# A change to a kernel

A Trainium2 kernel in raw Bass. Each change is traced through the code before it is run; then its result is given, and at the end why.

## The reference

~~~python
import numpy as np
import jax
import jax.numpy as jnp
def _softmax(x, axis=-1):
    return jax.nn.softmax(x, axis=axis)
def _gelu(x):
    return jax.nn.gelu(x, approximate=True)
def _silu(x):
    return jax.nn.silu(x)
def _sigmoid(x):
    return jax.nn.sigmoid(x)
def _layernorm(x, axis=-1, eps=1e-05):
    m = jnp.mean(x, axis=axis, keepdims=True)
    v = jnp.var(x, axis=axis, keepdims=True)
    return (x - m) / jnp.sqrt(v + eps)
def _scatter_add(tgt, idx, src, axis=0):
    return tgt.at[idx].add(src)
def _segment_sum(src, seg, n):
    return jax.ops.segment_sum(src, seg, n)
kernel_name = 'mk_adj_preln_d2_adj_r2_2010b6'
def setup_inputs(seed: int=0):
    np.random.seed(seed)
    _w = jnp.asarray
    def _rec_inputs():
        import jax
        import jax.numpy as jnp
        _gk = jax.random.key(seed)
        x = -0.000929 + 1 * jax.random.normal(jax.random.fold_in(_gk, 1), (8192, 64), jnp.float32)
        _a = jax.random.bernoulli(jax.random.fold_in(_gk, 2), 0.000244141, (8192, 8192))
        _a = jnp.logical_or(_a, jnp.swapaxes(_a, -1, -2))
        _a = jnp.logical_or(_a, jnp.eye(8192, dtype=bool))
        _af = _a.astype(jnp.float32)
        _af = _af * jax.random.uniform(jax.random.fold_in(_gk, 3), (8192, 8192), jnp.float32, 0.05, 1)
        adj = _af
        return (x, adj)
    x, adj = _rec_inputs()
    def _L0_gnn_setup():
        import jax, jax.numpy as jnp
        import numpy as np
        P_DROP = 0.1
        key = jax.random.key(seed)
        k1, k2, k3 = jax.random.split(key, 3)
        N, D = (8192, 64)
        x = jax.random.normal(k1, (N, D), dtype=jnp.float32)
        adj = jax.random.uniform(k2, (N, N), dtype=jnp.float32)
        u = jax.random.uniform(k3, (N, D), dtype=jnp.float32)
        return {'x': x, 'adj': adj, 'u': u}
    _L0_gnn_all = _L0_gnn_setup()
    _L0_gnn_in = {k: v for k, v in _L0_gnn_all.items() if k in ('u',)}
    del _L0_gnn_all
    def _L1_gnn_setup():
        import jax, jax.numpy as jnp
        import numpy as np
        N = 8192
        F_IN = 64
        F_OUT = 64
        key = jax.random.key(seed)
        k1, k2, k3 = jax.random.split(key, 3)
        inp = jax.random.normal(k1, (N, F_IN), dtype=jnp.float32)
        adj = jax.random.uniform(k2, (N, N), dtype=jnp.float32)
        limit = np.sqrt(6.0 / (F_IN + F_OUT)).astype(np.float32)
        W = jax.random.uniform(k3, (F_IN, F_OUT), dtype=jnp.float32, minval=-limit, maxval=limit)
        b = jnp.zeros((F_OUT,), dtype=jnp.float32)
        return {'input': inp, 'adj': adj, 'W': W, 'b': b}
    _L1_gnn_all = _L1_gnn_setup()
    _L1_gnn_in = {k: v for k, v in _L1_gnn_all.items() if k in ('W', 'b')}
    del _L1_gnn_all
    return {'x': x, 'adj': adj, 'L0_gnn_u': _L0_gnn_in['u'], 'L1_gnn_W': _L1_gnn_in['W'], 'L1_gnn_b': _L1_gnn_in['b']}
def reference(x, adj, L0_gnn_u, L1_gnn_W, L1_gnn_b):
    import jax
    import jax.numpy as jnp
    def _L0_gnn_ref(x, adj, u):
        import jax, jax.numpy as jnp
        import numpy as np
        P_DROP = 0.1
        keep = (u >= P_DROP).astype(x.dtype)
        x_drop = x * keep / (1.0 - P_DROP)
        return jnp.matmul(adj, x_drop)
    def _L1_gnn_ref(input, adj, W, b):
        import jax, jax.numpy as jnp
        import numpy as np
        N = 8192
        F_IN = 64
        F_OUT = 64
        h = input @ W
        out = adj @ h + b
        return out
    h = jnp.maximum(_layernorm(x, axis=-1), 0.0)
    x = x + _L0_gnn_ref(h, adj, L0_gnn_u)
    h = jnp.maximum(_layernorm(x, axis=-1), 0.0)
    x = x + _L1_gnn_ref(h, adj, L1_gnn_W, L1_gnn_b)
    return x
_drawn_inputs = setup_inputs
def setup_inputs(seed=0):
    import zlib
    import numpy as np
    out = dict(_drawn_inputs(seed))
    spreads = {'L1_gnn_b': (0.0, 0.1)}
    factors = {}
    for name, (base, spread) in spreads.items():
        noise = np.random.default_rng([zlib.crc32(name.encode()), seed]).standard_normal(out[name].shape)
        drawn = base * np.exp(spread * noise) if base else spread * noise
        out[name] = jnp.asarray(drawn.astype(out[name].dtype))
    for name, factor in factors.items():
        out[name] = (out[name] * factor).astype(out[name].dtype)
    return out
~~~

## The kernel

This version passes the check below. Parts that the changes do not touch are left out, as marked.

~~~python
import concourse.bass as bass
from concourse import mybir
from contextlib import ExitStack
P = 128
N = 8192
D = 64
BLK = 512
BLOCKS = N // BLK
TILES = BLK // P
HALVES = 2
HALF_BLK = BLK // HALVES
# ... lines 12 to 24 stand in the diff
BOTH_NODES = 2
TERMS = [(1, BOTH_NODES, A11_B11, True), (1, 1, S2_T2, True), (1, 1, S3_T3, True),
         (2, BOTH_NODES, A11_B11, True), (2, BOTH_NODES, S1_T1, True), (2, BOTH_NODES, S2_T2, True),
         (2, BOTH_NODES, S4_B22, False)]
# ... lines 29 to 31 left out
class Load:
    def __init__(self, kind, i, k):
        self.kind, self.i, self.k = kind, i, k
        self.size = 0.5 if kind == "top" and i == 0 else 1.0
        self.first = self.until = None
    def offset(self, i):
        return i % 2 * HALF_TILES * BLK if self.kind == "top" and self.i else 0
class Item:
    def __init__(self, kind, operands, k, row=None, unit=None, tiles=range(TILES)):
        self.kind, self.operands, self.k, self.row, self.unit, self.tiles = kind, operands, k, row, unit, tiles
        self.steps = 2 if kind == "one" else 3.5 if kind == "seven" else len(tiles)
        self.needs = k + 2 if tiles.stop == TILES or k else 1
# ... lines 44 to 186 stand in the diff
        for load in t.loads():
            if load.first is None:
                load.first = n
                loads.append(load)
            load.until = n
    sevens = [t for t in items if t.kind == "seven"]
    loads.sort(key=lambda load: load.first - (SEVEN_LOAD if items[load.first].kind == "seven" else 0))
    free, holder, count = [-1] * SLOTS, [None] * SLOTS, [0] * SLOTS
    for n, load in enumerate(loads):
        load.slot = min(range(SLOTS), key=lambda q: free[q])
        assert free[load.slot] < min(later.first for later in loads[n:]), "a block needs a slot that is still held"
        count[load.slot] += 1
        load.before, load.arrived = holder[load.slot], 16 * count[load.slot]
        holder[load.slot], free[load.slot] = load, load.until
    released = -1
# ... lines 202 to 210 stand in the diff
    for n, t in enumerate(items):
        if t.unit is not None:
            for half in range(2):
                if t.kind in ("one", "seven") or (t.kind == "both" and half != t.row % 2) \
                        or (t.kind == "mix" and half == 1):
                    unit_items[t.unit][half].append(n)
# ... lines 217 to 228 stand in the diff
        elif t.kind == "ahead":
            t.sum = Sum(t.row // 2, t.row % 2, n)
            t.sum.ahead = t.row
            sums.append(t.sum)
        elif t.kind in ("both", "seven"):
            if (t.row, t.kind) not in row_sum:
                row_sum[t.row, t.kind] = Sum(t.row // 2, t.row % 2, n)
                row_sum[t.row, t.kind].seven = t.row if t.kind == "seven" else None
                sums.append(row_sum[t.row, t.kind])
# ... lines 238 to 255 stand in the diff
    q_before = None
# ... lines 257 to 278 stand in the diff
    END = len(items)
    assert sorted(ahead_done) == list(range(1, BLOCKS))
    last = items[-1]
    assert last.kind == "pair" and last.sum.first == last.sum.last == END - 1 and finals[-1] == last.sum.p
# ... lines 283 to 290 left out
    def unit_tiles(m):
        tiles = width(m) // P
        at = tile_of(row_of(m), m * HALF_TILES if m < HALVES else 0)
# ... lines 294 to 296 left out
    with ExitStack() as ctx:
# ... lines 298 to 305 left out
        w_twice = sb("w_twice", [P, D + 1])
        bias = w_twice[:, D:D + 1]
        eps = sb("eps", [P, 2])
        quarters = sb("quarters", [P, QUARTERS, TILES // 2, HALF_BLK])
        mixed = sb("mixed", [P, SEVEN_SETS, 4, TILES // 2, D])
# ... lines 311 to 317 stand in the diff
        row_sums = ctx.enter_context(nc.psum_tensor("row_sums", [P, 2, BLK], f32))
        banks = ctx.enter_context(nc.psum_tensor("banks", [P, SUM_BANKS + SEVEN_BANKS, BLK], f32))
        centred = [banks[:, n, :] for n in range(SUM_BANKS + SEVEN_BANKS)] + [row_sums[:, 1, :]]
        centred = [bank.rearrange("p (t d) -> p t d", d=D) for bank in centred]
        block_arrived = [sem(f"block_arrived{n}") for n in range(SLOTS)]
        x_arrived = [sem(f"x_arrived{n}") for n in range(len(PARTS))]
        u_arrived = [sem(f"u_arrived{n}") for n in range(len(PARTS))]
        weights_arrived = sem("weights_arrived")
# ... lines 326 to 335 left out
        used = sem("used")
# ... lines 337 to 341 left out
        seven_mixed = sem("seven_mixed")
# ... lines 343 to 345 left out
        sum_added = sem("sum_added")
# ... lines 347 to 374 left out
        def _(sp):
            for n, (p0, p1) in enumerate(PARTS):
                t = slice(2 * p0 * TILES, 2 * p1 * TILES)
                sp.dma_start(x1[:, p0:p1, :], x[:, p0:p1, :]).then_inc(x_arrived[n], 16)
                sp.dma_start(u_sb[:, t, :], u[:, t, :]).then_inc(u_arrived[n], 16)
            for load in loads:
                if load.before is not None:
                    sp.wait_ge(used, load.before.until + 1)
# ... lines 383 to 388 left out
                elif load.kind == "top":
                    to, of = blocks[:, slot, :], adj[(2 * i + k) * BLOCKS, :, :]
                elif i == 0:
                    to = blocks[:, slot, :].rearrange("p (h c) -> p h c", h=HALVES)
                    of = adj[0:BLOCKS].rearrange("(h a) p (b c) -> a b p h c", h=HALVES, b=2)[k // 2, k % 2]
                else:
                    to, of = blocks[:, slot, :], adj[i * BLOCKS + k, :, :]
                sp.dma_start(to, of).then_inc(block_arrived[slot], 16)
# ... lines 397 to 400 left out
            for part in range(2):
                sp.wait_ge(finished_taken, PAIRS + part)
                sp.dma_start(out[:, last.sum.p, nodes_of(part)], x1[:, last.sum.p, nodes_of(part)])\
                    .then_inc(stored, 16)
            sp.wait_ge(stored, 16 * (PAIRS + 1))
        @block.gpsimd
# ... lines 407 to 414 stand in the diff
                half = centring[(1 - n) * D:(2 - n) * D, n * D:(n + 1) * D]
                nc.gpsimd.memset(half, -1.0 / D).then_inc(centring_made, 1)
            for n in range(2):
# ... lines 418 to 422 left out
        def _(act):
# ... lines 424 to 426 left out
                    .then_inc(x_squared, 1)
            def deviation_x(p):
                t = pair_tiles(p)
# ... lines 430 to 435 stand in the diff
            for p in range(PAIRS):
                squares_x(p)
                deviation_x(p)
            for m in range(UNITS):
                s = row_of(m)
                tiles = width(m) // P
# ... lines 442 to 449 left out
                if m == 0:
                    act.wait_ge(weights_arrived, 32)
# ... lines 452 to 456 left out
        def _(dve):
            def sum_squares_x(p):
                t = pair_tiles(p)
                dve.wait_ge(x_squared, p + 1)
                nc.vector.tensor_reduce(square[:, t], features[:, t, D:2 * D], AX.X, ALU.add).then_inc(x_summed, 1)
# ... lines 462 to 481 left out
            def unit_of_layer_1(m):
                s, tiles = row_of(m), width(m) // P
                shape = [P, tiles, D]
                mine, sums_of_row = turned[:, 0:tiles, :], x1_of(m)
                mean, var, std = total2[:, 0:tiles], square2[:, 0:tiles], dev2[:, 0:tiles]
                power = row_sums[:, m % 2, 0:tiles * D].rearrange("p (t d) -> p t d", d=D)
                dve.wait_ge(used, max(unit_last[m].values()) + 1)
                if s:
                    dve.wait_ge(sum_added, max(ahead_done[s], seven_done.get(s, 0)))
                for half in unit_last[m]:
                    row_steps[0] += 1
                    found = row_sums[half * D:(half + 1) * D, m % 2, 0:width(m)]
                    nc.vector.tensor_tensor(sums_of_row, sums_of_row, found, ALU.add).then_inc(row_summed, 1)
                    dve.wait_ge(row_summed, row_steps[0])
                if m:
                    dve.wait_ge(row_placed, m * (P // SQ))
                    dve.wait_ge(row_placed_act, m * (P // SQ))
                nc.vector.transpose(row_sums[x1_half(s), m % 2, 0:width(m)], sums_of_row).then_inc(row_turned, 1)
                dve.wait_ge(row_turned, m + 1)
                base = x1_half(s).start
                part = row_sums[base:base + SQ, m % 2, 0:width(m)].rearrange("p (t a f) -> p t a f", t=tiles, f=SQ)
                for a in range(P // SQ):
                    nc.vector.tensor_copy(turned[a * SQ:(a + 1) * SQ, 0:tiles, 0:SQ], part[:, :, a, :])\
                        .then_inc(row_placed, 1)
                dve.wait_ge(row_placed, (m + 1) * (P // SQ))
                dve.wait_ge(row_placed_act, (m + 1) * (P // SQ))
                link2(nc.vector.tensor_reduce(mean, mine, AX.X, ALU.add))
                link2(nc.vector.scalar_tensor_tensor(out=mine, in0=mean.unsqueeze(2).to_broadcast(shape),
                                                     scalar=-1.0 / D, in1=mine, op0=ALU.mult, op1=ALU.add))
                link2(nc.vector.tensor_tensor(power, mine, mine, ALU.mult))
                nc.vector.tensor_reduce(var, power, AX.X, ALU.add).then_inc(h2_summed, 1)
                dve.wait_ge(h2_dev, m + 1)
                link2(nc.vector.reciprocal(var, std))
                nc.vector.scalar_tensor_tensor(
                    out=features[:, unit_tiles(m), D:2 * D], in0=mine, scalar=0.0,
                    in1=var.unsqueeze(2).to_broadcast(shape), op0=ALU.max, op1=ALU.mult)\
                    .then_inc(h2_ready, 1)
            def make_quarters(t):
                a11, a12, a21, a22 = (quarter(t, nodes, tiles) for nodes in range(2) for tiles in range(2))
# ... lines 521 to 534 stand in the diff
                dve.wait_ge(seven_made, 4 * t.nth + 1)
                nc.vector.tensor_tensor(combined(t, 1), combined(t, 0), a11, ALU.subtract).then_inc(seven_made, 1)
            def make_last_quarter(t):
                if t.nth:
                    dve.wait_ge(used, sevens[t.nth - 1].n + 1)
# ... lines 540 to 552 stand in the diff
                    if nodes != BOTH_NODES:
                        to, found = to[:, nodes_of(nodes)], found[:, nodes_of(column)]
                    elif shared:
                        to = to.rearrange("p (h c) -> p h c", h=2)
                        found = found[:, nodes_of(column)].unsqueeze(1).to_broadcast([D, 2, HALF_BLK])
                    nc.vector.tensor_tensor(to, to, found, ALU.add).then_inc(sum_added, 1)
            def add_sum(q):
                at = slice(0, P) if q.half is None else slice(q.half * D, (q.half + 1) * D)
                dve.wait_ge(used, q.last + 1)
                if q.earlier:
                    dve.wait_ge(sum_added, q.earlier)
                else:
                    dve.wait_ge(xd_ready, PAIRS)
                mine = acc[at, q.p, :]
                if q.opens:
                    nc.vector.tensor_copy(mine, banks[at, q.bank, :]).then_inc(sum_added, 1)
                else:
                    nc.vector.tensor_tensor(mine, mine, banks[at, q.bank, :], ALU.add).then_inc(sum_added, 1)
                if q.ahead is not None:
                    at = slice((1 - q.half) * D, (2 - q.half) * D)
                    mine = x1[at, q.p, :]
                    nc.vector.tensor_tensor(mine, mine, banks[at, q.bank, :], ALU.add).then_inc(sum_added, 1)
            def pair_of_rows(p):
# ... lines 576 to 578 left out
                if n == 0:
                    dve.wait_ge(biased, UNITS)
                left, right = x1[:, p, 0:half], x1[:, p, half:BLK]
                nc.vector.tensor_tensor(left, left, bank[:, 0, 0:half], ALU.add).then_inc(rows_ready, 1)
# ... lines 583 to 592 left out
            def add_last(part):
                dve.wait_ge(last_summed, part + 1)
                dve.wait_ge(sum_added, last.sum.earlier + part)
                mine = acc[:, last.sum.p, nodes_of(part)]
                nc.vector.tensor_tensor(mine, mine, banks[:, last_bank(part), nodes_of(part)], ALU.add)\
                    .then_inc(sum_added, 1)
            def last_pair_of_rows(part):
                mine = x1[:, last.sum.p, nodes_of(part)]
                dve.wait_ge(finished_ready, PAIRS + part)
                nc.vector.tensor_tensor(mine, mine, final_banks(PAIRS - 1 + part)[:, 0, 0:BLK // 2], ALU.add)\
# ... lines 603 to 616 stand in the diff
            if END - 2 in final_end:
                pair_of_rows(final_end[END - 2])
            add_last(1)
# ... lines 620 to 622 left out
        def _(pe):
            def arrived(t):
                for load in t.loads():
                    if load.first == t.n:
                        pe.wait_ge(block_arrived[load.slot], load.arrived)
            def pieces(operand, k, j):
                i, loads = operand
                if i:
                    at = loads[0].offset(i) + (j % HALF_TILES if loads[0].kind == "top" else j) * BLK
                    return [(slice(0, BLK), blocks[:, loads[0].slot, at:at + BLK])]
                found = []
                for half in range(HALVES):
                    at = ((half if loads[0].kind == "again" else k % 2) * TILES + j) * HALF_BLK
# ... lines 636 to 639 left out
            def layer_1(t, operand, k, j, half, last):
                at = slice(half * D, (half + 1) * D)
                (nodes, tile), = pieces(operand, k, j)
# ... lines 643 to 649 stand in the diff
                    half, at = j % 2, j * HALF_BLK
                    done = nc.tensor.matmul(row_sums[half * D:(half + 1) * D, t.unit % 2, 0:HALF_BLK],
                                            features[:, tile_of(t.k + j // TILES, j % TILES), 0:D],
# ... lines 653 to 656 left out
            def layer_1_ahead(t, j, half):
                at = slice(half * D, (half + 1) * D)
# ... lines 659 to 661 left out
            def layer_2(t, operand, j, half):
                at = slice(half * D, (half + 1) * D)
# ... lines 664 to 666 left out
                                        stop=t.n == t.sum.last and j == t.tiles[-1])
            def layer_2_of_row_0(t, n):
                for q in (2 * n, 2 * n + 1):
# ... lines 670 to 676 stand in the diff
                b11, b12, b21, b22 = (features_of(t, tiles, layer) for tiles in range(2) for layer in (1, 2))
                t1, t2, t3, t4 = (mixed[:, t.set, n, :, :] for n in range(4))
                opens, closes = t.n == t.sum.first, t.n == t.sum.last
                def product(to, of, by, j, first=False):
                    bank, half, column = to
                    return nc.tensor.matmul(banks[half * D:(half + 1) * D, SUM_BANKS + bank, nodes_of(column)],
                                            by[:, j, :], of[:, j, :], start=opens and first and j == 0,
                                            stop=closes and j == 1, skip_group_check=True)
                def of_layer_1(half, nodes, of, by, j):
                    nc.tensor.matmul(row_sums[half * D:(half + 1) * D, t.unit % 2, nodes_of(nodes)], by[:, j, :],
# ... lines 687 to 693 stand in the diff
                for j in range(2):
                    of_layer_1(j, 0, a12, b21, j)
                pe.wait_ge(seven_made, 4 * t.nth + 2)
# ... lines 697 to 699 left out
                pe.wait_ge(seven_made, 4 * t.nth + 4)
                for j in range(2):
                    product(S2_T2, s2, t2, j)
                    done = product(S4_B22, s4, b22, j)
# ... lines 704 to 709 left out
            def multiply(t):
# ... lines 711 to 715 left out
                if t.sum is not None:
                    pe.wait_ge(h2_ready, t.needs)
                    if t.n == t.sum.first and t.sum.before is not None:
                        pe.wait_ge(sum_added, t.sum.before.done)
# ... lines 720 to 724 left out
                else:
                    for j in t.tiles:
                        if t.kind == "one":
                            done = layer_1(t, t.operands[0], t.k, j, j % 2, j >= TILES - 2)
                        elif t.kind == "both":
                            layer_1(t, t.operands[0], t.k, j, 1 - s % 2, j == TILES - 1)
                            done = layer_2(t, t.operands[0], j, s % 2)
                        elif t.kind == "ahead":
                            layer_1_ahead(t, j, 1 - s % 2)
                            done = layer_2(t, t.operands[0], j, s % 2)
                        elif t.kind == "pair":
                            lower(t, j)
                            done = layer_2(t, t.operands[1], j, 1)
                        else:
                            lower(t, j)
                            done = layer_1(t, t.operands[1], t.k1, j, 1, j == TILES - 1)
                done.then_inc(used, 1)
            def finish(n, r, c, bank, acc_of):
                return nc.tensor.matmul(final_banks(n)[c * D:(c + 1) * D, bank, 0:acc_of.shape[1]],
                                        w_twice[r * D:(r + 1) * D, 0:D], acc_of, start=True, stop=True)
            def finish_pair(p):
# ... lines 746 to 752 stand in the diff
                pe.wait_ge(sum_added, closing[pair_end[p]].done)
                for part in range(2):
                    for r in range(2):
                        done = finish(n, r, 1 - r if part == 0 else r, part,
                                      acc[r * D:(r + 1) * D, p, nodes_of(part)])
                done.then_inc(finished_ready, 1)
            def multiply_last(part):
                if part == 0:
                    pe.wait_ge(h2_ready, last.needs)
                    pe.wait_ge(sum_added, last.sum.before.done)
                    arrived(last)
                else:
                    pe.wait_ge(sum_added, last.sum.earlier)
# ... lines 766 to 775 left out
                done.then_inc(last_summed, 1)
            def finish_last(part):
                pe.wait_ge(rows_ready, 2 * (PAIRS - 2 + part))
                pe.wait_ge(finished_taken, PAIRS - 2 + part)
                pe.wait_ge(sum_added, last.sum.earlier + 1 + part)
                for r in range(2):
                    done = finish(PAIRS - 1 + part, r, 1 - r, 0, acc[r * D:(r + 1) * D, last.sum.p, nodes_of(part)])
                done.then_inc(finished_ready, 1)
            pe.wait_ge(centring_made, 5)
            for p in range(PAIRS):
# ... lines 786 to 791 left out
                done.then_inc(x_centred, 1)
# ... lines 793 to 802 left out
def kernel(x, adj, L0_gnn_u, L1_gnn_W, L1_gnn_b):
# ... lines 804 to 809 left out
    left = blocks[0].reshape(PAIRS, 2, P, TILES, HALVES, HALF_BLK).transpose(4, 0, 2, 1, 3, 5)
    top = blocks[2:, 0].reshape(PAIRS - 1, 2, P, HALVES, HALF_TILES, BLK).transpose(0, 3, 2, 1, 4, 5)
    blocks = np.ascontiguousarray(blocks).reshape(BLOCKS, BLOCKS, P, TILES * BLK)
    blocks[0] = left.reshape(BLOCKS, P, TILES * BLK)
    blocks[2:, 0] = top.reshape(BLOCKS - 2, P, TILES * BLK)
    blocks = blocks.reshape(BLOCKS * BLOCKS, P, TILES * BLK)
    by_feature = np.asarray(x).reshape(PAIRS, 2, BLK, D)[:, ::-1].transpose(1, 3, 0, 2)
# ... lines 817 to 823 stand in the diff
    bass_gnn(nc, *args, out)
    r = run_bass_kernel_spmd(nc, [{f"in_{name}": a for name, a in arrays.items()}], core_ids=[0])
    rows = r.results[0]["out"].reshape(2, D, PAIRS, BLK)[::-1]
    return np.ascontiguousarray(rows.transpose(2, 0, 3, 1)).reshape(N, D)
~~~

## The check

Each version is built for the chip and then run in the instruction-level simulator with its race detector on. The run must end, and the outputs must be finite and agree with the reference within bounds. A version can fail by a data race, a semaphore race, a deadlock, NaN or inf, wrong values, a read of memory that it has not written, or a refusal by the build. The simulator fills memory that was never written with NaN and refuses most reads of bytes that still belong to an earlier tile.

## Change 1, to the kernel above

~~~diff
--- before.py
+++ after.py
@@ -12,13 +12,28 @@
 HALF_TILES = TILES // HALVES
 UNITS = BLOCKS + 1
 PAIRS = BLOCKS // 2
-KEPT = 2
-SLOTS = 16
-AHEAD_ROWS, AHEAD_TO = 2, BLOCKS
-SEVEN_FROM = 4
-SEVEN_LOAD, SEVEN_MADE, SEVEN_SETS, QUARTERS, SEVENS = 2, 3, 2, 5, 12
+SLOTS = 18
+SEVEN_LOAD, SEVEN_MADE, SEVEN_SETS, QUARTERS = 2, 3, 2, 5
 SUM_BANKS, SEVEN_BANKS = 4, 2
-STEP, BLOCK_LOAD, LANDING, MARGIN, H2_LEAD, SEVEN_OFF, LATE_OFF = 0.858, 2.49, 1.6, 8.0, 8.0, (12.0, 8.0), (14.0, 30.0)
+ORDER = """
+h0 h2 h4 h6 h8 h10 h12 h14 i6 i8 i10 i12 t1 t2 t3 t4 t5 t6 t7 t8 t9 t10 t11 t12 t13 t14 t15 i14 i4 i2 i0 o1.6
+o1.7 o1.8 o1.9 o1.10 m0.5 u1 u2 u3 u4 u5 u6 u7 u8 u9 u10 u11 u12 u13 u14 u15 o1.11 o1.12 o1.13 o1.14 o1.15
+o1.4 o1.3 o1.2 o1.1 o2.6 o2.7 o2.8 o2.9 p0.1 b2.1 a3.1 a4.1 a5.1 a6.1 a7.1 o2.10 a8.1 o2.11 a9.1 o2.12 a10.1
+o2.13 o2.14 a11.1 o2.15 a12.1 o2.5 a13.1 o2.4 a14.1 o2.3 a15.1 o2.2 o3.7 o3.8 o3.9 o3.10 o3.11 o3.12 m2.6 b3.2
+p0.2 o3.13 o3.14 o3.15 o3.5 o3.4 o3.3 o4.8 o4.9 o4.10 o4.11 o4.12 o4.13 s4.3 p2.3 p0.3 o4.14 s4.2 o4.15 o4.7
+o4.6 o4.5 o4.4 o5.9 o5.10 o5.11 o5.12 o5.13 o5.14 m4.8 s5.4 p2.4 p0.4 s5.2 o5.15 s5.3 o5.7 o5.6 o5.5 o6.10
+o6.11 o6.12 o6.13 o6.14 o6.15 s6.5 p4.5 p2.5 s6.2 s6.3 o6.9 s6.4 o6.8 o6.7 o6.6 o7.11 o7.12 o7.13 o7.14 r0.5
+m6.10 s7.6 p4.6 s7.2 s7.3 o7.15 s7.4 o7.9 s7.5 o7.8 o7.7 o8.12 o8.13 o8.14 o8.15 r2.6 s8.7 p6.7 p4.7 s8.2 s8.3
+s8.4 o8.11 s8.5 o8.10 s8.6 o8.9 o8.8 o9.13 o9.14 r0.6 o9.15 o9.11 m8.12 s9.8 s9.2 p6.8 s9.3 s9.4 s9.5 s9.6
+r2.7 o9.10 s9.7 o9.9 o10.14 r0.7 o10.15 o10.13 r4.8 s10.9 s10.2 p8.9 s10.3 p6.9 s10.4 s10.5 o10.12 s10.6 s10.7
+o10.11 s10.8 r2.8 o10.10 o11.15 r0.8 o11.13 r4.9 m10.14 s11.2 s11.10 s11.3 p8.10 s11.4 s11.5 s11.6 o11.12 r2.9
+s11.7 s11.8 s11.9 o11.11 r0.9 o12.15 r6.10 o12.14 r4.10 s12.11 s12.2 s12.3 p10.11 s12.4 p8.11 s12.5 s12.6
+s12.7 o12.13 r2.10 s12.8 s12.9 s12.10 o12.12 r0.10 r6.11 o13.14 r4.11 r2.11 m12.15 s13.2 s13.3 s13.12 s13.4
+p10.12 s13.5 s13.6 s13.7 s13.8 s13.9 o13.13 s13.10 s13.11 r0.11 r8.12 o14.15 r6.12 r4.12 s14.13 s14.2 s14.3
+p12.13 s14.4 s14.5 p10.13 s14.6 s14.7 s14.8 s14.9 r2.12 s14.10 o14.14 s14.11 s14.12 r0.12 r8.13 r6.13 r4.13
+m14.15 s15.2 s15.3 s15.4 b15.14 s15.5 s15.6 p12.14 s15.7 s15.8 s15.9 s15.10 r2.13 s15.11 s15.12 s15.13 r0.13
+r10.14 r8.14 r6.14 r4.14 r2.14 r0.14 p14.15 p12.15 r10.15 r8.15 r6.15 r4.15 r2.15 r0.15
+"""
 PARTS = [(0, PAIRS // 2), (PAIRS // 2, PAIRS)]
 PART_OF = [n for n, (p0, p1) in enumerate(PARTS) for _ in range(p0, p1)]
 A11_B11, S2_T2, S1_T1, S4_B22, S3_T3 = (0, 0, 0), (0, 0, 1), (1, 0, 0), (0, 1, 0), (0, 1, 1)
@@ -44,143 +59,48 @@
         self.sum = None
     def loads(self):
         return [load for _, loads in self.operands for load in loads]
+    def sum_needs(self):
+        return None if self.kind == "one" else self.needs
 class Sum:
     def __init__(self, p, half, n):
-        self.p, self.half, self.first, self.ahead, self.seven = p, half, n, None, None
-def stays(i, k):
-    return k <= i // 2 * 2 + 1 + KEPT
-def merged(queues, windows):
-    total = sum(t.steps * STEP for q in queues for t in q)
-    done, now, out = [0] * len(queues), 0.0, []
-    while any(d < len(q) for d, q in zip(done, queues)):
-        best = None
-        for n, q in enumerate(queues):
-            if done[n] == len(q):
-                continue
-            begin, end = windows[n][0], max(total - windows[n][1], windows[n][0] + 1.0)
-            if now < begin and any(d < len(r) and now >= w[0] for d, r, w in zip(done, queues, windows)):
-                continue
-            at = begin + (end - begin) * (done[n] + 0.5) / len(q)
-            if best is None or at < best[0]:
-                best = (at, n)
-        t = queues[best[1]][done[best[1]]]
-        done[best[1]] += 1
-        out.append(t)
-        now += t.steps * STEP
-    return out
-class Order:
-    def __init__(self):
-        self.whole = {}
-        self.left = [[Load("left", half, pair) for pair in range(PAIRS)] for half in range(HALVES)]
-        self.top = [[Load("top", p, half) for p in range(PAIRS)] for half in range(HALVES)]
-        self.waiting = []
-    def operand(self, i, k):
+        self.p, self.half, self.first, self.ahead, self.seven, self.rest_of = p, half, n, None, None, None
+def ordered():
+    whole = {}
+    left = [[Load("left", half, pair) for pair in range(PAIRS)] for half in range(HALVES)]
+    top = [[Load("top", p, half) for p in range(PAIRS)] for half in range(HALVES)]
+    def operand(i, k):
         if i == 0:
-            return i, [self.left[half][k // 2] for half in range(HALVES)]
-        return i, [self.whole.setdefault((i, k), Load("whole", i, k))]
-    def one(self, s, k):
-        return Item("one", [self.operand(s, k)], k, s, s + 1)
-    def both(self, s, k):
-        spread = k * max(0, s - SEVENS) // s != (k + 1) * max(0, s - SEVENS) // s
-        whole = s < SEVEN_FROM or spread or (s, k) == (BLOCKS - 1, BLOCKS - 2)
-        return Item("both" if whole else "seven", [self.operand(s, k)], k, s, s + 1)
-    def layer_1_of(self, s):
-        far = [j for j in range(s, BLOCKS) if not stays(s, j)]
-        near = [j for j in range(s, BLOCKS) if stays(s, j)]
-        return [self.one(s, j) for j in far + near[::-1]]
-    def layer_1_of_half(self, half):
-        near = [pair for pair in range(PAIRS) if stays(0, 2 * pair)]
-        far = [pair for pair in range(PAIRS) if not stays(0, 2 * pair)]
-        return [Item("one", [(0, [self.left[half][pair]])], 2 * pair, 0, half)
-                for pair in (near + far if half == 0 else far + near[::-1])]
-    def layer_2_of(self, k, ones):
-        late = []
-        if k % 2 == 0:
-            other = ones.pop(0)
-            late.append(Item("mix", [self.operand(k, k), other.operands[0]], k, k + 1, k + 2))
-            late[-1].k1 = other.k
-        if 0 < k < BLOCKS - 1:
-            late.append(self.both(k + 1, k))
-        for p in range(PAIRS - 1, -1, -1):
-            if 2 * p + 1 <= k:
-                if stays(2 * p, k):
-                    late.append(Item("pair", [self.operand(2 * p, k), self.operand(2 * p + 1, k)], k))
-                else:
-                    again = [(i, [Load("again", i, k)]) for i in (2 * p, 2 * p + 1)]
-                    self.waiting.append((min(k + 2, BLOCKS), Item("pair", again, k)))
-        return late
-    def first_rows(self):
-        items, kept, more, ready, here = [], [], [], [], set()
-        array = transfer = 0.0
-        self.taken = set()
-        for unit in range(AHEAD_ROWS + HALVES):
-            s = unit - 1
-            if unit < HALVES:
-                own = self.layer_1_of_half(unit)
-            else:
-                ones = self.layer_1_of(s)
-                own = [self.both(s, j) for j in range(1, s - 1) if (s, j) not in self.taken]
-                for t in self.layer_2_of(s - 1, ones):
-                    (kept if all(load in here for load in t.loads()) else more).append(t)
-                own += ones
-            if 1 <= unit <= HALVES:
-                half = unit - 1
-                for i in range(1, BLOCKS):
-                    tiles = range(half * HALF_TILES, (half + 1) * HALF_TILES)
-                    more.append(Item("ahead", [(i, [self.top[half][i // 2]])], 0, i, None, tiles))
-                    self.taken.add((i, 0))
-            if unit > HALVES:
-                for i in range(s + 1, AHEAD_TO):
-                    more.append(Item("ahead", [self.operand(i, s - 1)], s - 1, i))
-            while own or any(t.unit == unit for t in kept + more):
-                kept_now = [t for t in kept if t.needs <= len(ready) and ready[t.needs - 1] <= array]
-                more_now = [t for t in more if ready[t.needs - 1] <= array]
-                if kept_now and (array < transfer + BLOCK_LOAD + LANDING or not (own or more_now)):
-                    t = kept_now[0]
-                elif more_now and (not own or array < transfer + BLOCK_LOAD + LANDING + MARGIN):
-                    t = more_now[0]
-                elif own:
-                    t = own[0]
-                else:
-                    array = min(ready[t.needs - 1] for t in kept + more)
-                    continue
-                for queue in (kept, more, own):
-                    if t in queue:
-                        queue.remove(t)
-                if t.kind == "ahead":
-                    self.taken.add((t.row, t.k))
-                for load in t.loads():
-                    if load not in here:
-                        here.add(load)
-                        transfer += BLOCK_LOAD * load.size
-                        array = max(array, transfer + LANDING)
-                array += t.steps * STEP
-                items.append(t)
-            ready.append(array + H2_LEAD)
-        for t in [t for t in more if t.k == 0 and t.kind == "ahead"]:
-            items.append(t)
-            more.remove(t)
-        return items, kept + [t for t in more if t.kind != "ahead"]
-    def items(self):
-        items, left = self.first_rows()
-        for s in range(AHEAD_ROWS + 1, BLOCKS + 1):
-            ones = self.layer_1_of(s)
-            both = left + [self.both(s, j) for j in range(s - 1) if s < BLOCKS and (s, j) not in self.taken]
-            left = []
-            late = self.layer_2_of(s - 1, ones)
-            again = [t for at, t in self.waiting if at <= s]
-            if s == BLOCKS:
-                items += [t for t in again if t.k < s - 1] + late + [t for t in again if t.k == s - 1]
-            else:
-                work = STEP * sum(t.steps for t in ones + both + late)
-                loads = BLOCK_LOAD * (len(ones) + len(both) + 1)
-                again = again[:max(0, int((0.97 * work - loads) / (2 * BLOCK_LOAD - 4 * STEP * 0.97)))]
-                items += merged([both, ones, again, late], [SEVEN_OFF, (0, 0), (0, 0), LATE_OFF])
-            self.waiting = [w for w in self.waiting if w[1] not in again]
-        assert not self.waiting
-        return items
+            return i, [left[half][k // 2] for half in range(HALVES)]
+        return i, [whole.setdefault((i, k), Load("whole", i, k))]
+    items = []
+    for word in ORDER.split():
+        kind, numbers = word[0], [int(number) for number in word[1:].split(".")]
+        if kind in "hi":
+            k, half = numbers[0], "hi".index(kind)
+            items.append(Item("one", [(0, [left[half][k // 2]])], k, 0, half))
+        elif kind in "tu":
+            i, half = numbers[0], "tu".index(kind)
+            tiles = range(half * HALF_TILES, (half + 1) * HALF_TILES)
+            items.append(Item("ahead", [(i, [top[half][i // 2]])], 0, i, None, tiles))
+        elif kind == "m":
+            k, j = numbers
+            items.append(Item("mix", [operand(k, k), operand(k + 1, j)], k, k + 1, k + 2))
+            items[-1].k1 = j
+        elif kind == "p":
+            i, k = numbers
+            items.append(Item("pair", [operand(i, k), operand(i + 1, k)], k))
+        elif kind == "r":
+            i, k = numbers
+            items.append(Item("pair", [(n, [Load("again", n, k)]) for n in (i, i + 1)], k))
+        elif kind == "a":
+            i, k = numbers
+            items.append(Item("ahead", [operand(i, k)], k, i))
+        else:
+            i, k = numbers
+            items.append(Item({"o": "one", "b": "both", "s": "seven"}[kind], [operand(i, k)], k, i, i + 1))
+    return items
 def plan():
-    items = Order().items()
+    items = ordered()
     loads = []
     for n, t in enumerate(items):
         t.n = n
@@ -202,9 +122,20 @@
     for load in loads:
         released = max(released, load.before.until if load.before else -1)
         load.released = released
+    sets, mixes = [None] * SEVEN_SETS, 0
     for n, t in enumerate(sevens):
-        t.nth, t.set = n, n % SEVEN_SETS
-        t.at = max(t.n - SEVEN_MADE, t.loads()[0].released, sevens[n - SEVEN_SETS].n if n >= SEVEN_SETS else 0)
+        t.nth, t.mixed_after, t.mixes = n, None, True
+        for q in range(SEVEN_SETS):
+            if sets[q] is not None and sets[q].k == t.k:
+                t.set, t.mixes = q, False
+        if t.mixes:
+            t.set = min(range(SEVEN_SETS), key=lambda q: sets[q].n if sets[q] else -1)
+            t.mixed_after = sets[t.set]
+            mixes += 1
+        t.mixed = 4 * mixes if t.mixes else sets[t.set].mixed
+        sets[t.set] = t
+        t.at = max(t.n - SEVEN_MADE, t.loads()[0].released, sevens[n - 2].n if n >= 2 else 0,
+                   t.mixed_after.n if t.mixed_after else 0)
         t.at_last = max(t.at, sevens[n - 1].n if n else 0)
         assert t.at_last < t.n
     unit_items = {m: [[], []] for m in range(UNITS)}
@@ -217,12 +148,24 @@
     unit_first = {m: {half: h[0] for half, h in enumerate(halves) if h} for m, halves in unit_items.items()}
     unit_last = {m: {half: h[-1] for half, h in enumerate(halves) if h} for m, halves in unit_items.items()}
     unit_end = {max(t.n for t in items if t.unit == m): m for m in range(UNITS)}
-    assert all(t.at >= max(n for n, m in unit_end.items() if m < t.unit) + 2 for t in sevens)
-    sums, row_sum = [], {}
+    end_of = {m: n for n, m in unit_end.items()}
+    assert [end_of[m] for m in range(UNITS)] == sorted(end_of.values())
+    for t in items:
+        assert t.unit is None or t.unit < 2 or t.n > end_of[t.unit - 2]
+        assert t.sum_needs() is None or t.n > end_of[t.needs - 1]
+    for t in sevens:
+        t.at, t.at_last = max(t.at, end_of[t.unit - 1]), max(t.at_last, end_of[t.unit - 1])
+        assert t.at_last < t.n
+    sums, row_sum, pair_before = [], {}, None
     for n, t in enumerate(items):
         if t.kind == "pair":
-            t.sum = Sum(t.operands[0][0] // 2, None, n)
-            sums.append(t.sum)
+            p = t.operands[0][0] // 2
+            if pair_before is not None and pair_before.sum.p == p and t.n < len(items) - 1:
+                t.sum = pair_before.sum
+            else:
+                t.sum = Sum(p, None, n)
+                sums.append(t.sum)
+            pair_before = t
         elif t.kind == "mix":
             t.sum = Sum(t.k // 2, 0, n)
             sums.append(t.sum)
@@ -238,18 +181,26 @@
             t.sum = row_sum[t.row, t.kind]
         if t.sum is not None:
             t.sum.last = n
+    rests = []
+    for q in sums:
+        if q.seven is not None:
+            q.rest = Sum(q.p, q.half, q.first)
+            q.rest.rest_of, q.rest.last = q, end_of[q.seven + 1]
+            rests.append(q.rest)
     done, ahead_done, opened, seven_done = 0, {}, set(), {}
-    for q in sorted(sums, key=lambda q: q.last):
+    for q in sorted(sums + rests, key=lambda q: (q.last, q.rest_of is not None)):
         q.earlier = done
         halves = {(q.p, half) for half in ((0, 1) if q.half is None else (q.half,))}
-        assert not halves & opened or halves <= opened
-        q.opens = not halves & opened
-        opened |= halves
-        done += len(TERMS) if q.seven is not None else 1 if q.ahead is None else 2
+        if q.seven is not None:
+            done += sum(layer == 1 for layer, _, _, _ in TERMS)
+            seven_done[q.seven] = done
+        else:
+            assert not halves & opened or halves <= opened
+            q.opens = not halves & opened
+            opened |= halves
+            assert not (q.rest_of and q.opens)
+            done += sum(layer == 2 for layer, _, _, _ in TERMS) if q.rest_of else 1 if q.ahead is None else 2
         q.done = done
-        if q.seven is not None:
-            assert not q.opens
-            seven_done[q.seven] = done
         if q.ahead is not None:
             ahead_done[q.ahead] = done
     bank_free, bank_of = [-1] * (SUM_BANKS + SEVEN_BANKS), [None] * (SUM_BANKS + SEVEN_BANKS)
@@ -257,22 +208,25 @@
     for q in sums:
         if q.seven is not None:
             q.before = q_before or max((r for r in bank_of[SUM_BANKS:] if r), key=lambda r: r.done)
-            q_before = q
+            q_before = q.rest
+            assert q.first > q.before.last
             continue
         q.bank = min(range(SUM_BANKS if q.last >= sevens[0].n else len(bank_free)), key=lambda b: bank_free[b])
         assert bank_free[q.bank] < q.first, "more open sums than banks"
         q.before = bank_of[q.bank]
         bank_free[q.bank], bank_of[q.bank] = q.last, q
     pair_end = {}
-    for q in sums:
+    for q in sums + rests:
         pair_end[q.p] = max(pair_end.get(q.p, -1), q.last)
     finals = sorted(range(PAIRS), key=lambda p: pair_end[p])
-    return items, loads, sums, sevens, ahead_done, seven_done, unit_first, unit_last, unit_end, pair_end, finals
+    rests_at = {q.last: q for q in rests}
+    return (items, loads, sums, sevens, ahead_done, seven_done, unit_first, unit_last, unit_end, pair_end, finals,
+            rests_at)
 def bass_gnn(nc, x, adj, u, wb, out):
     f32 = mybir.dt.float32
     ALU, ACT, AX = mybir.AluOpType, mybir.ActivationFunctionType, mybir.AxisListType
     (items, loads, sums, sevens, ahead_done, seven_done, unit_first, unit_last, unit_end, pair_end,
-     finals) = plan()
+     finals, rests_at) = plan()
     closing = {q.last: q for q in sums}
     final_of = {p: n for n, p in enumerate(finals)}
     final_end = {pair_end[p]: p for p in finals}
@@ -311,7 +265,7 @@
         total2 = sb("total2", [P, TILES])
         square2 = sb("square2", [P, TILES])
         dev2 = sb("dev2", [P, TILES])
-        turned = mixed[:, 0, 0:2, :, :].rearrange("p n t d -> p (n t) d")
+        turned = quarters[:, 0, :, :].rearrange("p t (h d) -> p (t h) d", d=D)[:, 0:TILES, :]
         centring = mixed[:, 1, 0, :, :].rearrange("p t d -> p (t d)")
         square, dev = mixed[:, 1, 1, 0, :], mixed[:, 1, 1, 1, :]
         u_sb = acc[:, :, :].rearrange("p a (t d) -> p (a t) d", d=D)
@@ -407,8 +361,6 @@
         def _(pool):
             nc.gpsimd.memset(eps[:, 0:1], EPS).then_inc(cleared, 1)
             nc.gpsimd.memset(eps[:, 1:2], (1.0 - DROP) ** 2 * EPS).then_inc(cleared, 1)
-            pool.dma_start(w_twice[0:D, :], wb).then_inc(weights_arrived, 16)
-            pool.dma_start(w_twice[D:P, :], wb).then_inc(weights_arrived, 16)
             nc.gpsimd.memset(centring[:, :], 0.0).then_inc(centring_made, 1)
             pool.wait_ge(centring_made, 1)
             for n in range(2):
@@ -430,6 +382,8 @@
                 act.wait_ge(x_summed, p + 1)
                 nc.scalar.activation(dev[:, t], square[:, t], ACT.Sqrt, bias=eps[:, 1:2],
                                      scale=(1.0 - DROP) ** 2 / D).then_inc(x_dev, 1)
+            act.dma_start(w_twice[0:D, :], wb).then_inc(weights_arrived, 16)
+            act.dma_start(w_twice[D:P, :], wb).then_inc(weights_arrived, 16)
             act.wait_ge(cleared, 2)
             nc.scalar.activation(dev[:, 0:1], eps[:, 0:1], ACT.Sqrt).then_inc(warm, 1)
             act.wait_ge(warm, 1)
@@ -521,14 +475,17 @@
                 b11, b12, b21, b22 = (features_of(t, tiles, layer) for tiles in range(2) for layer in (1, 2))
                 t1, t2, t3, t4 = (mixed[:, t.set, n, :, :] for n in range(4))
                 dve.wait_ge(h2_ready, t.unit)
-                if t.nth >= SEVEN_SETS:
-                    dve.wait_ge(used, sevens[t.nth - SEVEN_SETS].n + 1)
-                nc.vector.tensor_tensor(t1, b12, b11, ALU.subtract).then_inc(seven_mixed, 1)
-                nc.vector.tensor_tensor(t3, b22, b12, ALU.subtract).then_inc(seven_mixed, 1)
-                dve.wait_ge(seven_mixed, 4 * t.nth + 1)
-                nc.vector.tensor_tensor(t2, b22, t1, ALU.subtract).then_inc(seven_mixed, 1)
-                dve.wait_ge(seven_mixed, 4 * t.nth + 3)
-                nc.vector.tensor_tensor(t4, b21, t2, ALU.subtract).then_inc(seven_mixed, 1)
+                if t.nth >= 2:
+                    dve.wait_ge(used, sevens[t.nth - 2].n + 1)
+                if t.mixes:
+                    if t.mixed_after is not None:
+                        dve.wait_ge(used, t.mixed_after.n + 1)
+                    nc.vector.tensor_tensor(t1, b12, b11, ALU.subtract).then_inc(seven_mixed, 1)
+                    nc.vector.tensor_tensor(t3, b22, b12, ALU.subtract).then_inc(seven_mixed, 1)
+                    dve.wait_ge(seven_mixed, t.mixed - 3)
+                    nc.vector.tensor_tensor(t2, b22, t1, ALU.subtract).then_inc(seven_mixed, 1)
+                    dve.wait_ge(seven_mixed, t.mixed - 1)
+                    nc.vector.tensor_tensor(t4, b21, t2, ALU.subtract).then_inc(seven_mixed, 1)
                 dve.wait_ge(block_arrived[t.loads()[0].slot], t.loads()[0].arrived)
                 nc.vector.tensor_tensor(combined(t, 0), a21, a22, ALU.add).then_inc(seven_made, 1)
                 nc.vector.tensor_tensor(a21, a11, a21, ALU.subtract).then_inc(seven_made, 1)
@@ -540,13 +497,11 @@
                 dve.wait_ge(seven_made, 4 * t.nth + 3)
                 nc.vector.tensor_tensor(combined(t, 2), quarter(t, 0, 1), combined(t, 1), ALU.subtract)\
                     .then_inc(seven_made, 1)
-            def add_seven(q):
+            def add_seven(q, of):
                 dve.wait_ge(used, q.last + 1)
-                for n, (layer, nodes, (bank, half, column), shared) in enumerate(TERMS):
-                    if n == 0:
-                        dve.wait_ge(sum_added, q.earlier)
-                    elif TERMS[n - 1][0] == layer:
-                        dve.wait_ge(sum_added, q.earlier + n)
+                terms = [term for term in TERMS if (term[0] == 2) == (of is not q)]
+                for n, (layer, nodes, (bank, half, column), shared) in enumerate(terms):
+                    dve.wait_ge(sum_added, of.earlier + n)
                     at = q.half if layer == 2 else 1 - q.half
                     to = (acc if layer == 2 else x1)[at * D:(at + 1) * D, q.p, :]
                     found = banks[half * D:(half + 1) * D, SUM_BANKS + bank, :]
@@ -603,14 +558,19 @@
                     .then_inc(finished_taken, 1)
             for n in range(END - 1):
                 if n in closing:
-                    (add_sum if closing[n].seven is None else add_seven)(closing[n])
+                    if closing[n].seven is None:
+                        add_sum(closing[n])
+                    else:
+                        add_seven(closing[n], closing[n])
+                if n in unit_end:
+                    unit_of_layer_1(unit_end[n])
+                if n in rests_at:
+                    add_seven(rests_at[n].rest_of, rests_at[n])
                 for t in sevens:
                     if t.at == n:
                         make_quarters(t)
                     if t.at_last == n:
                         make_last_quarter(t)
-                if n - 1 in unit_end:
-                    unit_of_layer_1(unit_end[n - 1])
                 if n - 1 in final_end:
                     pair_of_rows(final_end[n - 1])
             add_last(0)
@@ -643,7 +603,7 @@
                 start, started[t.unit, half] = not started[t.unit, half], True
                 return nc.tensor.matmul(row_sums[at, t.unit % 2, nodes], features[:, tile_of(k, j), 0:D], tile,
                                         start=start, stop=last and t.n == unit_last[t.unit][half],
-                                        skip_group_check=t.row >= SEVEN_FROM)
+                                        skip_group_check=True)
             def layer_1_of_half_row(t):
                 load = t.operands[0][1][0]
                 for j in range(2 * TILES):
@@ -670,7 +630,8 @@
                     part, j = divmod(q, TILES)
                     nodes, tile = pieces(t.operands[0], t.k, j)[part]
                     nc.tensor.matmul(banks[0:D, t.sum.bank, nodes], features[:, tile_of(t.k, j), D:2 * D], tile,
-                                     start=j == 0, stop=j == TILES - 1)
+                                     start=t.n == t.sum.first and q == 0,
+                                     stop=t.n == t.sum.last and j == TILES - 1, skip_group_check=True)
             def seven(t):
                 a11, a12, s3, a22 = (quarter(t, nodes, tiles) for nodes in range(2) for tiles in range(2))
                 s1, s2, s4 = (combined(t, n) for n in range(3))
@@ -687,7 +648,7 @@
                                      of[:, j, :], start=not started[t.unit, half], stop=t.n == unit_last[t.unit][half],
                                      skip_group_check=True)
                     started[t.unit, half] = True
-                pe.wait_ge(seven_mixed, 4 * t.nth + 4)
+                pe.wait_ge(seven_mixed, t.mixed)
                 for j in range(2):
                     product(A11_B11, a11, b11, j, first=True)
                     of_layer_1(1, 1, a22, t4, j)
@@ -746,7 +707,7 @@
                 n = final_of[p]
                 if n == 0:
                     pe.wait_ge(weights_arrived, 32)
-                    pe.wait_ge(sum_added, max(seven_done.values()))
+                    pe.wait_ge(sum_added, max(q.done for q in rests_at.values()))
                 if n >= 2:
                     pe.wait_ge(rows_ready, 2 * (n - 1))
                     pe.wait_ge(finished_taken, n - 1)
@@ -817,7 +778,7 @@
     wb = np.concatenate([np.asarray(L1_gnn_W), np.asarray(L1_gnn_b)[:, None]], axis=1)
     arrays = {"x": np.ascontiguousarray(by_feature).reshape(P, PAIRS, BLK), "adj": blocks,
               "u": by_partition(L0_gnn_u).reshape(P, N // P, D), "wb": np.ascontiguousarray(wb)}
-    nc = bacc.Bacc("TRN2", target_bir_lowering=False, num_devices=1)
+    nc = bacc.Bacc("TRN2", target_bir_lowering=False, num_devices=1, dynamic_dma_scratch_size=1024)
     args = [nc.dram_tensor(f"in_{name}", a.shape, mybir.dt.from_np(a.dtype), kind="ExternalInput").ap()
             for name, a in arrays.items()]
     out = nc.dram_tensor("out", (P, PAIRS, BLK), mybir.dt.float32, kind="ExternalOutput").ap()
~~~

### Trace

1. The hunks in order.
- Constants: `SLOTS` 16 to 18; the computed order becomes the `ORDER` string.
- `Item.sum_needs`, `Sum.rest_of`, `ordered()` replace `Order`.
- `plan`: mixed sets shared by equal k, with `t.mixed`, `t.mixed_after`, and new `t.at`.
- Unit asserts; `at` and `at_last` are raised to `end_of[t.unit - 1]`; consecutive pairs of one p share a `Sum`.
- `rests` split a seven's `sum_added` counts into layers 1 and 2.
- `turned` moves from `mixed` to `quarters[:, 0]`.
- Weight DMAs move from Pool to ACT.
- `make_quarters` mixes conditionally; `add_seven(q, of)`; the DVE loop is reordered.
- PE: `skip_group_check`, row-0 start flags, the `seven_mixed` wait, the `finish_pair` wait.
- DMA scratch becomes 1024.

2. Does `ORDER` cover every block once? Layer 1 diagonal and above: row 1 has 6-10, m0.5, 11-15, 4, 3, 2, 1; row 7 has 11-14, m6.10, 15, 9, 8, 7; row 13 has 14, m12.15, 13; row 15 has m14.15. Below the diagonal: t/u give k=0, `a` and `b2.1` give k=1, row 3 has b3.2, row 10 has s10.9 and 2-8, row 15 has 2-13 and b15.14. Layer 2 pairs: p=0 has k=1..15, p=2 has 5..15, p=6 has 13, 14, 15. All are present once.

3. Do items precede their features? m0.5 needs 2, after i0 = `end_of[1]`. u1 needs 2, likewise. p0.1 needs 3, after o1.1. m8.12 needs 10, after o8.8. m14.15 needs 16; unit 15 ends at s14.12, directly before it. The new asserts agree.

4. Space, in bytes per partition. Blocks 18 x 8192 = 147456; quarters 5 x 2 x 256 x 4 = 10240; mixed 4096; x1 and acc 16384 each; features, 64 tiles x 128 columns x 4, 32768; `w_twice` 260; eps 8; three statistics 48. The sum is 227644. The Trainium skill's SBUF page gives 224 KiB active, 229376, and a default descriptor carveout of 16 KiB; with 1024 reserved, about 228,200 remain, about 500 spare. Before, 211260 against about 212,800 left about 1,500. Growth is 16384 - 15360 = 1024. Some declarations are left out, but small ones fit. Pool issues no visible DMA any more, so the small ring has no visible user.

5. Can `turned` in `quarters[:, 0]` overwrite a live quarter? The slice is [P, 2, 256], rearranged to eight groups of 64, first four taken: [P, 4, 64], legal. At n = `end_of[m]` the loop calls `unit_of_layer_1(m)` before any `make_quarters` of that n. A seven made earlier has at < n and at >= `end_of[unit-1]`, so its unit is at most m and its item is at or before `end_of[m]`. `dve.wait_ge(used, max(unit_last[m].values()) + 1)` waits for it before `turned` is written. ACT's placement body is left out, but `row_placed_act` is a separate contribution after this unit's `row_turned`. In the other direction, the next `make_quarters` waits `h2_ready >= t.unit`, raised by the last reader of `turned`. Whatever index `combined` uses, the argument covers all five quarters.

6. Shared mixes. First mix: `t.mixed` = 4, waits 1 and 3, PE waits 4. Mix r: waits 4r-3 and 4r-1, after t1 and t2 respectively. A reused set inherits its old count, already reached. Does a new mix overwrite a set PE still reads? `mixed_after` is the set's most recent user, and `dve.wait_ge(used, t.mixed_after.n + 1)` covers all earlier users because PE items finish in order. `centring` in set 1 was consumed long before, behind `h2_ready`.

7. `seven_made` counts 4 per seven, so `make_last_quarter` of n-1 must precede `make_quarters` of n. `at_last` of n-1 is bounded by its own at and `sevens[n-2].n`. For n, at includes `sevens[n-2].n`, and any `mixed_after.n` of n-1 is at most that; releases, positions and unit ends rise. At equal n the loop visits n-1 first. s12.2 then s12.3: the latter's last quarter is at s12.2's item, before its own, so no cycle.

8. The `sum_added` split. Layer 1 has 3 terms, layer 2 has 4. In `add_seven`, `of is q` selects layer 1; the rest selects layer 2; each waits `of.earlier + n`. DVE order at n is closing, unit, rest, as in the sort key `(q.last, q.rest_of is not None)`. Seven banks must survive until the rest: the next row's seven has `before` = rest and PE waits `sum_added >= before.done`; s5.4 follows o4.4 = `end_of[5]`, so no deadlock. A rest's half was opened by the t items, so `opens` is false.

9. Moving the unit one item earlier: it waits `used` = n+1 and `seven_done[s]`, whose layer-1 additions were already issued. `ahead_done` sums close earlier too. PE items up to n need only DVE work of earlier n. Row banks alternate by `m % 2`, and unit m+2 starts after `end_of[m]`, so PE writes the other bank; the first-item wait is left out.

10. Pair merging. In pair sequence only p0.1 and p0.2 are adjacent with equal p. Row 0 now starts at first and q == 0 only. By the Trainium skill's PSUM page, `first_mm` clears bits for the whole bank over the written quadrants; q = 4 then finds clear bits in columns 256-511 and overwrites. On p0.2 all bits are set and it adds. Partitions 64-127 are other quadrants. The final item opens its own sum; its body is left out.

11. Weight DMAs on ACT: two increments of 16 on `weights_arrived`, both consumers wait 32, destinations disjoint. `finish_pair` waits the greatest rest, and the first final, p14.15, follows s15.13, so it terminates.

12. Slot and bank availability is asserted in `plan`; the full simulation of 18 slots cannot be finished on paper, though held sets look modest. No fault was found. The riskiest new access is `turned` inside `quarters`, closed by the `used` wait in `unit_of_layer_1` with `at >= end_of[t.unit - 1]`. The remaining risk is the margin of about 500 bytes. The forecast is a pass.

Verdict before the run: it passes the check (chance of passing: 88 in 100).

### Result

The version passed the check.

## Why change 1 passed

A near version gave wrong values:

~~~text
output 0 (8192, 64): relative error 2.173e-02 (under 2e-2 is asked for); farthest at (56, 45): 2.839603900909424 for 5.664850234985352
~~~

From that version to this one:

~~~diff
--- before.py
+++ after.py
@@ -631,5 +631,6 @@
                     nodes, tile = pieces(t.operands[0], t.k, j)[part]
                     nc.tensor.matmul(banks[0:D, t.sum.bank, nodes], features[:, tile_of(t.k, j), D:2 * D], tile,
-                                     start=j == 0, stop=j == TILES - 1)
+                                     start=t.n == t.sum.first and q == 0,
+                                     stop=t.n == t.sum.last and j == TILES - 1, skip_group_check=True)
             def seven(t):
                 a11, a12, s3, a22 = (quarter(t, nodes, tiles) for nodes in range(2) for tiles in range(2))
~~~

The place that the near version breaks is the merged sum. `plan()` now gives a pair item the previous pair's `Sum` when both have the same p. In `ORDER` only `p0.1` and `p0.2` are neighbours among the pair items with equal p, so two items accumulate into one bank that is read out after the second.

In the near version `layer_2_of_row_0` kept `start=j==0`, true in every item. Its start in `p0.2` cleared the bits and overwrote what `p0.1` had left, in both column halves, so block row 0 lost its layer-2 term for k = 1. The message fits: the farthest element, (56, 45), lies in rows 0 to 511, block row 0, whose layer-2 sum is built in `banks[0:D, ...]` before the product with `w_twice`, and the value is finite but about half. The bound was just missed, at 2.173e-02.

In this version `start=t.n == t.sum.first and q == 0` starts once per sum. The PSUM page of the Trainium skill says that a first matmul clears the bits of the whole 2 KiB bank in its quadrants, and that later ones overwrite where the bit is clear and add where it is set. So q = 4 of `p0.1` overwrites the second half, and `p0.2` adds. In the kernel before, `start=j==0` was right because each pair item had its own `Sum`.

On a chip. No chip run of this version is shown, and a pass in the simulator leaves that open.

The trace in hindsight. The forecast was right. Step 10 decided it: it found the one merged pair, followed the start flag to q = 4 and to `p0.2`, and used the zero region.

Step 3 is false in "directly before it": between `s14.12` and `m14.15` stand four items, `r0.12`, `r8.13`, `r6.13` and `r4.13`. The order it claims still holds.

Step 4's space total rested on declarations left out, and step 12 left the slots and banks to the asserts; the pass shows that 18 slots fit the build and that the asserts hold. Steps 5 and 10 also rested on unprinted bodies. Step 12 named another access as the riskiest, while the near version shows the start flag to be a real one.

To carry over. When a change lets two items share one PSUM accumulation, check that every matmul helper takes its start flag from the first item of the sum, not from its own loop index; then check that one start clears the bits for all columns the sum uses.
